# A change to a kernel

A Trainium2 kernel in raw Bass. Each change is traced through the code before it is run; then its result is given, and at the end why.

## The inputs

The reference program's inputs, by name, type and shape:

~~~text
L0_attn_x: float32 [8, 256, 128]
L0_attn_Wq: float32 [1024, 128]
L0_attn_Wk: float32 [1024, 128]
L0_attn_Wv: float32 [2048, 128]
L0_attn_Wb: float32 [16, 128]
L0_attn_Wa: float32 [16, 128]
L0_attn_A_log: float32 [16]
L0_attn_dt_bias: float32 [16]
L0_attn_Wo: float32 [128, 2048]
L0_attn_conv_q: float32 [1024, 4]
L0_attn_conv_k: float32 [1024, 4]
L0_attn_conv_v: float32 [2048, 4]
L0_ffn_weight: float32 [128, 128]
L1_attn_wq: float32 [128, 128]
L1_attn_wk: float32 [32, 128]
L1_attn_wv: float32 [32, 128]
L1_attn_wo: float32 [128, 128]
L1_ffn_Wr: float32 [8, 128]
L1_ffn_Wg: float32 [8, 512, 128]
L1_ffn_Wu: float32 [8, 512, 128]
L1_ffn_Wd: float32 [8, 128, 512]
~~~

## The kernel

This version passes the check below. Parts that the changes do not touch are left out, as marked.

~~~python
import concourse.bass as bass
from concourse import mybir
from contextlib import ExitStack
F32 = mybir.dt.float32
BF16 = mybir.dt.bfloat16
ALU = mybir.AluOpType
ACT = mybir.ActivationFunctionType
AX = mybir.AxisListType
NB, T, D = 8, 256, 128
H, DK, DV = 16, 64, 128
NE, DFF = 8, 512
NP = NB // 2
NT = 16
# ... lines 14 to 16 left out
NN = NP * NG
RK = 10
LAG = 9
NTL = (4 * 128 * 2 + 127 * NE) // 128
NWT = 4
# ... lines 22 to 24 left out
def program(nc, x_d, wqkv_d, conv_d, wab_d, gate_d, wo_d, sgn_d, awq_d, awk_d, awv_d, awo_d,
            wr_d, wall_d, acst_d, ident_d, bmask_d, emask_d, lmask_d, sel_d, reset_d, tri_d, amask_d, disp_d, out_d):
    with ExitStack() as ctx:
# ... lines 28 to 32 left out
        X = sb("X", [128, NT, 128])
# ... lines 34 to 44 left out
        WQ = sb("WQ", [128, 6144])
        wqkv = WQ[:, 0:4096]
        wo = WQ[:, 4096:6144].rearrange("p (h d) -> p h d", h=H)
# ... lines 48 to 51 left out
        CS = SM[:, 5632:5888].rearrange("p (q k h) -> p q k h", q=NP, k=4)
        gate = SM[0:80, 6400:6405]
        EX = SM[:, 0:3072].rearrange("p (i t) -> p i t", i=6)
        ahead = nc.dram_tensor("ahead", (NP, H, 2, 2, 256), F32, kind="Internal").ap()
# ... lines 56 to 69 left out
        scratch = nc.dram_tensor("scratch", (4, 12, 32, 32), F32, kind="Internal").ap()
# ... lines 71 to 74 left out
        vy = sb("vy", [128, 2, 2, 259])
        kc = sb("kc", [128, 2, 512])
        vc = sb("vc", [128, 2, 512])
        et = sb("et", [128, 2, 512])
        qb = sb("qb", [128, 2, 512])
        xT = sb("xnT", [128, 3, 512])
        xn = sb("xn", [128, 4, 128])
        st = sb("st", [128, 2, 40])
        RR = sb("RR", [128, 2, 4, GH])
        KQf = flat(KQ[:, :, :, :, :])
        WT = [KQf[:, 1536 * i:1536 * i + 1536] for i in range(NWT)]
        disp = KQf[:, 6144:6421]
        ahead_of, all_ones, kvs, pidx, kv128 = disp[:, 0:128], disp[:, 128:256], disp[:, 256:272], disp[:, 272:273], disp[:, 273:277]
        W2 = KQf[:, 8192:10240]
        sgn = sb("sgn", [128, 128])
        awq = W2[:, 0:1024].rearrange("p (x c) -> p x c", x=8)
        awk = W2[:, 1024:1280].rearrange("p (x c) -> p x c", x=2)
        awv, wr = W2[:, 1280:1312], W2[:, 1312:1320]
        tri = W2[:, 1320:1448].rearrange("p (t a b) -> p t a b", t=2, a=8)
        amask = W2[:, 1448:1512]
        amaskT = amask.bitcast(BF16)
        awo = W2[:, 1512:2024].rearrange("p (m n) -> p m n", m=4)
        XS = WQ[:, 0:128 * NTL].rearrange("p (k d) -> p k d", d=128)
        XE = WQ[:, 2048:2048 + 128 * NTL]
        YG = WQ[:, 4096:5120].rearrange("p (a t d) -> p a t d", a=2, t=4)
        R01 = WQ[:, 5120:5184].rearrange("p (a t e) -> p a t e", a=2, t=4)
        M01 = WQ[:, 5184:5248].rearrange("p (a t e) -> p a t e", a=2, t=4)
        SEL = WQ[:, 5248:5280].rearrange("p (t e) -> p t e", t=4)
        SL = WQ[:, 5280:5312].rearrange("p (t e) -> p t e", t=4)
        TL, ST8, EN = (WQ[:, o:o + 8] for o in (5312, 5320, 5328))
        SF = WQ[:, 5336:5344].rearrange("p (a t) -> p a t", a=2)
        EK = WQ[:, 5344:5344 + NTL]
        T84 = WQ[:, 5360:5392].rearrange("p (e k) -> p e k", e=8)
        T88 = WQ[:, 5392:5456].rearrange("p (a b) -> p a b", a=8)
        TK8 = WQ[:, 5456:5456 + 8 * NTL].rearrange("p (k e) -> p k e", e=8)
        WAB = WQ[:, 5584:5600].rearrange("p (q a t) -> p q a t", q=2, a=2)
# ... lines 111 to 117 stand in the diff
        Vf, YFf, kyf, vyf = flat(Vt[:, :, :, :, :]), flat(YF[:, :, :]), flat(ky[:, :, :, :]), flat(vy[:, :, :, :])
        PT = [[AMf[:, i * 512:(i + 1) * 512] for i in range(8)], [Vf[:, i * 512:(i + 1) * 512] for i in range(8)]]
        MXP = [SM[:, o:o + 1024].bitcast(BF16).rearrange("p (c x m n) -> p c x m n", c=2, x=2, m=4) for o in (0, 1024)]
        QT = [SM[:, o:o + 1024].bitcast(BF16).rearrange("p (x m t) -> p x m t", x=2, m=4) for o in (2048, 3072)]
        KT = [SM[:, o:o + 256].bitcast(BF16).rearrange("p (x t) -> p x t", x=2) for o in (4096, 4352)]
        VZ = [SM[:, o:o + 256].rearrange("p (c g d) -> p c g d", c=2, g=4) for o in (4608, 4864)]
        kb = [SM[:, 5120:5632], SU[:, 0:512]]
        MXf = [SM[:, o:o + 32] for o in (5632, 5664)]
        MX = [m.rearrange("p (c x m g) -> p c x m g", c=2, x=2, m=4) for m in MXf]
        CT = [flat(U[:, :, :, :]).rearrange("p (c n) -> p c n", c=2), AMf[:, 8192:9216].rearrange("p (c n) -> p c n", c=2)]
        RC = [flat(YP[:, :, :]), YFf[:, 0:512]]
        ab = [[kc[:, i, :] for i in range(2)], [kyf[:, i * 512:i * 512 + 512] for i in range(2)]]
        yb = [[vc[:, i, :] for i in range(2)], [vyf[:, i * 512:i * 512 + 512] for i in range(2)]]
        RG = [et[:, 0, :], et[:, 1, :], qb[:, 0, :], qb[:, 1, :]]
        CMP = flat(XP[:, :, :])[:, 0:256].rearrange("p (t a b) -> p t a b", t=4, a=8)
        CM2 = flat(XP[:, :, :])[:, 256:512].rearrange("p (t a b) -> p t a b", t=4, a=8)
        LG = sb("LG", [128, 4, 8])
        SC = sb("SC", [128, 4, 8])
        S1 = sb("S1", [128, 4])
        CB = sb("CB", [128, 4, 8])
        (l_x, l_id, l_wq, l_cv, l_wgs, l_msk, l_rw, l_as) = (
            sem(f"l_{n}") for n in ("x", "id", "wq", "cv", "wgs", "msk", "rw", "as"))
        l_aw, l_dp = sem("l_aw"), sem("l_dp")
        s_row, s_ring = sem("s_row"), [sem("s_ring0"), sem("s_ring1")]
        s_out = sem("s_out")
        s_set, s_zero, s_gexp = sem("s_set"), sem("s_zero"), sem("s_gexp")
        s_nst, s_nag, s_nvar, s_nrs, s_nxn, s_ntr, s_nxT = (
            sem(f"s_n{n}") for n in ("st", "ag", "var", "rs", "xn", "tr", "xT"))
        s_kproj, s_kcopy, s_ktap, s_kconv, s_ktanh, s_kfin, s_ksq, s_ksel = (
            sem(f"s_k{n}") for n in ("proj", "copy", "tap", "conv", "tanh", "fin", "sq", "sel"))
        s_vproj, s_vcopy, s_vtap, s_vconv, s_vtanh, s_vfin, s_vtr, s_vV = (
            sem(f"s_v{n}") for n in ("proj", "copy", "tap", "conv", "tanh", "fin", "tr", "V"))
# ... lines 150 to 163 left out
        s_rp, s_rd, s_re, s_ps = (sem(f"s_{n}") for n in ("rp", "rd", "re", "ps"))
        s_sb, s_rc = sem("s_sb"), [sem("s_rc0"), sem("s_rc1")]
        s_z, s_sc, s_xl, s_xp, s_xc, s_yc, s_yd, s_yg = (sem(f"s_{n}") for n in ("z", "sc", "xl", "xp", "xc", "yc", "yd", "yg"))
        s_wt = [sem(f"s_wt{i}") for i in range(NWT)]
# ... lines 168 to 194 left out
        ALL = slice(0, 128)
        NORMS = [(a, p, 4 * p, 4, xT[:, p % 3, :]) for a, p in
                 (("l0", 0), ("l0", 1), ("l0", 2), ("sg", 0), ("l0", 3), ("sg", 1), ("sg", 2))]
        NORMS += [("at", 0, 0, 4, xT[:, 2, :]), ("sg", 3, 12, 4, xT[:, 0, :]), ("at", 1, 4, 4, xT[:, 2, :])]
        for p in range(NP):
            NORMS.append(("ex", p, 4 * p, 4, xT[:, (p + 1) % 2, :]))
            if p + 2 < NP:
                NORMS.append(("at", p + 2, 4 * p + 8, 4, xT[:, 2, :]))
        NI = {(a, i): k for k, (a, i, _, _, _) in enumerate(NORMS)}
        GAP = {}
        for p in range(NP):
            if p:
                GAP[NG * p + 2] = ("gates", p)
            if 1 <= p < NP - 1:
                GAP[NG * p + 7] = ("norm", ("l0", p + 1))
            if p < NP - 1:
                GAP[NG * p + 21] = ("norm", ("sg", p))
                GAP[NG * p + 22] = ("signed", p)
        for p in range(1, NP):
            GAP[NG * (p + 1)] = ("sources", p)
        GAP[NN + LAG - 1] = ("norm", ("at", 0))
        assert len(GAP) == 4 * NP - 1
        def gap(s, kind):
            k, v = GAP[s] if s in GAP else (None, None)
            return v if k == kind else None
        GROUPS = [(g, c) for g in range(4) for c in range(2)]
        BSTEPS = [(0, g, 0) for g in range(4)] + [(1, g, m0) for g in range(4) for m0 in (0, 2)]
        STEPS = [("kv", 0)] + [("q", r) for r in range(4)] + [("rest", 0)] + [("max", k) for k in range(12)]
        STEPS += [("rest", 1)] + [("turn", k) for k in range(4)] + [("exp", a) for a in range(6)] + [("sum", 0), ("exp", 6), ("pv", 0)]
        STEPS += [("exp", a) for a in range(7, 12)] + [("sum", 1), ("pv", 1), ("fin", 0)]
        DSTEPS = [(0, g, 0) for g in range(4)] + [(1, g, t) for g in range(4) for t in range(2)]
        SH, NA = 8, 40
# ... lines 227 to 233 stand in the diff
                ITEMS[NA * (p + 1) + 11 + BEHIND["tiles"][p == NP - 1] + k] = (p, k)
        NIT = max(AT["total"]) + 1
        def behind(it, kind):
            return AT[kind][it] if it in AT[kind] else None
        NORM_AT = {NA * q + 33: ("at", q + 1) for q in range(NP - 1)}
        MORE = {NN + LAG: (0, 8), NN + LAG + 1: (8, 10), NN + LAG + 2: (18, 8)}
        DRAIN = 26
        def step(it, ch):
            q, i = (it - SH * ch) // NA, (it - SH * ch) % NA
            return (q,) + STEPS[i] if 0 <= q < NP and i < len(STEPS) else (0, "none", 0)
        USE5 = []
        for it in range(NIT):
            if it in NORM_EX:
                USE5.append(NORM_EX[it])
            if behind(it, "router") is not None:
                USE5.append(("router", behind(it, "router")))
            if behind(it, "count") is not None:
                USE5.append(("places", behind(it, "count")))
            for ch in range(2):
                q, kind, k = step(it, ch)
                if kind in ("kv", "sum", "fin"):
                    USE5.append((kind, 2 * q + ch, k))
            if it in NORM_AT:
                USE5.append(NORM_AT[it])
        def bank5(j):
            return bank[5] if j > 1 else bank[3]
        def bankP(q, ch):
            return bank[6 + ch] if q or ch else bank[2]
        def read5(use):
            if use[0] in ("at", "ex"):
                return s_nxT, NI[use] + 1
# ... lines 265 to 280 left out
        def _(e):
            e.dma_start(X[:, :, :], x_d.rearrange("b (c p) d -> p (b c) d", p=128)).then_inc(l_x, 16)
# ... lines 283 to 317 left out
                    e.wait_ge(s_tt, n)
                for a in range(4):
                    e.wait_ge(s_bo[a], 16 * n + 16)
                    e.dma_start(SU[32 * a:32 * a + 8, 0:1024], scratch[a].rearrange("(m c) r t -> m c (r t)", c=3)[:, 0:2, :]).then_inc(s_bi, 16)
            def weights():
                e.wait_ge(s_gk, 3 * (NN - 2))
                for dst, src in ((flat(awq), awq_d), (flat(awk), awk_d), (awv, awv_d), (wr, wr_d), (flat(tri), tri_d), (amask, amask_d),
                                 (flat(awo), awo_d)):
                    e.dma_start(dst, src).then_inc(l_aw, 16)
            lengths(0)
            for i in range(6):
                spread(0, i)
            e.wait_ge(s_set, NS_SET - 1)
            for k in range(0, NTL, 2):
                m = min(2, NTL - k)
                e.dma_start(xs.rearrange("(p r) d -> p r d", p=128)[:, k:k + m, :],
                            idle[:, 0:256 * m].bitcast(F32).rearrange("p (r d) -> p r d", d=128)).then_inc(s_z, 16)
            for n in range(NN):
                if n + 1 < NN:
                    if (n + 1) % NG == 0: lengths((n + 1) // NG)
                    for i in range(6):
                        spread(n + 1, i)
                blocks(n)
                if n == NN - 3: weights()
            e.wait_ge(s_gk, 3 * NN)
            e.dma_start(disp, disp_d).then_inc(l_dp, 16)
            def rows_in(p):
                e.wait_ge(s_sc, 128 * p + 128)
                e.wait_ge(s_xp, 4 * p)
                for b in range(4):
                    w = min(4, NTL - 4 * b)
                    e.dma_start(XS[:, 4 * b:4 * b + w, :],
# ... lines 350 to 358 stand in the diff
                    e.wait_ge(s_xe, 8 * p + 4 + k + 1)
                    e.dma_start(out_d[t // 2, (t % 2) * 128:(t % 2) * 128 + 128, :], X[:, t, :]).then_inc(s_out, 16)
            rows_in(0)
            for p in range(NP):
                for k in range(NTL):
                    if p + 1 < NP and k == 12: rows_in(p + 1)
                    result(p, k)
                    if p and k == 12: put(p - 1)
            put(NP - 1)
            e.wait_ge(s_out, 16 * NT)
        @block.tensor
        def _(e):
            def norm(key, b, free, value):
                i = NI[key]
                _, _, _, w, _ = NORMS[i]
                e.wait_ge(s_nxn, i + 1)
                if i != 1:
                    e.wait_ge(free, value)
                if i:
                    e.wait_ge(s_nxT, i)
                for k in range(w):
                    ins = e.transpose(b[:, k * 128:(k + 1) * 128], xn[:, k, :], ident[:, :])
                ins.then_inc(s_ntr, 1)
            def gap_wait(s):
                p = gap(s, "gates")
                if p is not None:
                    e.wait_ge(s_gd, 7 * p + 2)
                key = gap(s, "norm")
                if key is not None:
                    e.wait_ge(s_nxT, NI[key] + 1)
                p = gap(s, "signed")
                if p is not None:
# ... lines 391 to 600 left out
            norm(("l0", 0), bank[0], l_x, 16)
            e.wait_ge(l_wq, 16)
            for t in range(NK0):
# ... lines 604 to 611 left out
                if t == 13:
                    norm(("l0", 1), bank[5], s_nxn, 2)
# ... lines 614 to 625 left out
            def att(ch, it):
# ... lines 627 to 630 left out
                if kind == "kv":
                    if q:
                        e.wait_ge(s_dc[ch], 2 * q)
                    elif ch:
                        e.wait_ge(s_gn, NP)
# ... lines 636 to 673 left out
                elif kind == "turn":
# ... lines 675 to 727 left out
            def router(p):
                x = xT[:, (p + 1) % 2, :]
                e.wait_ge(s_nxT, NI["ex", p] + 1)
# ... lines 731 to 746 left out
            def turn(p):
                e.wait_ge(s_xl, 64 * p + 64)
                if p:
                    e.wait_ge(s_rg, NTL * p)
                    e.wait_ge(s_h, NTL * p)
# ... lines 752 to 755 left out
                for b in range(4):
                    for k in range(4 * b, min(4 * b + 4, NTL)):
                        ins = e.transpose(bank[b][:, (k % 4) * 128:(k % 4) * 128 + 128], XS[:, k, :], ident[:, :])
                    ins.then_inc(s_xp, 1)
            def gate_mm(p, k):
                f = NTL * p + k
                if k == 0:
                    e.wait_ge(s_xc, 4 * p + 4)
                e.wait_ge(s_wt[f % NWT], 16 * (f // NWT) + 16)
                if f >= 2:
                    e.wait_ge(s_rg, f - 1)
                for jj in range(4):
                    ins = e.matmul(bank[f % 2][:, jj * 128:jj * 128 + 128], WT[f % NWT][:, jj * 128:jj * 128 + 128],
                                   XE[:, 128 * k:128 * k + 128], start=True, stop=True)
                ins.then_inc(s_g, 1)
            def up_mm(p, k):
                f = NTL * p + k
                if f >= 2:
                    e.wait_ge(s_h, f - 1)
                for jj in range(4):
                    ins = e.matmul(bank[2 + f % 2][:, jj * 128:jj * 128 + 128], WT[f % NWT][:, 512 + jj * 128:640 + jj * 128],
                                   XE[:, 128 * k:128 * k + 128], start=True, stop=True)
                ins.then_inc(s_u, 1)
            def down_mm(p, k, part):
                f = NTL * p + k
                if part[0] == 0:
                    if f:
                        e.wait_ge(s_yc, f)
                    else:
                        e.wait_ge(s_sgx, NP)
                    e.wait_ge(s_h, f + 1)
                for jj in part:
                    ins = e.matmul(bank[4][:, (f % 4) * 128:(f % 4) * 128 + 128], HB[f % 4][:, jj * 128:jj * 128 + 128],
                                   WT[f % NWT][:, 1024 + jj * 128:1152 + jj * 128], start=jj == 0, stop=jj == 3)
                if part[-1] == 3:
                    ins.then_inc(s_dn, 1)
            def expert(p, n):
                k = n // 2
                if n == 2 * NTL:
                    down_mm(p, NTL - 1, range(4))
# ... lines 796 to 801 left out
            def idle_at(it):
                return NA + 39 < it < NA * NP + 8 and it not in ITEMS and behind(it, "turn") is None
            def iteration(it):
                if it in NORM_EX:
                    norm(NORM_EX[it], bank[5], *free5(NORM_EX[it]))
# ... lines 807 to 810 left out
                if behind(it, "turn") is not None:
                    turn(behind(it, "turn"))
# ... lines 813 to 820 left out
                if it in NORM_AT:
                    norm(NORM_AT[it], bank[5], *free5(NORM_AT[it]))
# ... lines 823 to 826 left out
            for s in range(LAG, NN + LAG + 3):
# ... lines 828 to 840 left out
                if gap(s, "norm") is not None: norm(gap(s, "norm"), bank[0], s_vV, 2 * g - 1)
# ... lines 842 to 883 left out
            for it in range(DRAIN, NIT):
                iteration(it)
                if it == DRAIN + 1:
                    norm(("sg", NP - 1), bank[5], s_yfo, NN)
                if it == DRAIN + 3:
                    signed_mm(NP - 1, bank[4], s_x, 8 * NN)
        @block.scalar
        def _(e):
            def norm(key):
                i = NI[key]
                _, _, _, w, home = NORMS[i]
                e.wait_ge(s_ntr, i + 1)
                b = bank[0] if i != 1 and i <= NI["at", 0] else bank[5]
                return e.activation(home[:, 0:w * 128], b[:, 0:w * 128], ACT.Copy).then_inc(s_nxT, 1)
# ... lines 898 to 1000 left out
            norm(("l0", 0))
            e.wait_ge(s_set, NS_SET - 1)
            for t in range(NK0):
# ... lines 1004 to 1014 left out
                if t == 13:
                    norm(("l0", 1))
# ... lines 1017 to 1062 left out
            def relu(p, k):
                f = NTL * p + k
# ... lines 1065 to 1068 left out
            def ycopy(p, k):
                f = NTL * p + k
                e.wait_ge(s_dn, f + 1)
                if p:
                    e.wait_ge(s_yd, 16 * NTL * p)
                e.activation(YS[:, k, :], bank[4][:, (f % 4) * 128:(f % 4) * 128 + 128], ACT.Copy).then_inc(s_yc, 1)
            def expert(p, n):
                k = n // 2
                if n == 2 * NTL:
                    ycopy(p, NTL - 1)
# ... lines 1079 to 1082 left out
            def turn(p):
# ... lines 1084 to 1086 left out
            def iteration(it):
                if it in NORM_EX:
                    norm(NORM_EX[it])
                if behind(it, "turn") is not None:
                    turn(behind(it, "turn"))
# ... lines 1092 to 1098 left out
                if it in NORM_AT:
                    norm(NORM_AT[it])
# ... lines 1101 to 1104 left out
            for s in range(LAG, NN + LAG + 3):
# ... lines 1106 to 1115 left out
                if gap(s, "norm") is not None: norm(gap(s, "norm"))
# ... lines 1117 to 1151 left out
            for it in range(DRAIN, NIT):
                iteration(it)
                if it == DRAIN + 1:
                    norm(("sg", NP - 1))
        @block.vector
        def _(e):
            def norm(key, part=0):
                i = NI[key]
                _, _, t0, w, _ = NORMS[i]
                if part == 2:
                    pass
                elif key[0] == "sg":
                    e.wait_ge(s_x, 8 * NG * (key[1] + 1))
                elif key[0] == "at":
                    e.wait_ge(s_sgx, key[1] + 1)
                s = st[:, i % 2, :]
                st6, mv, rs = (s[:, o:o + k * 4].rearrange("p (k w) -> p k w", k=4) for o, k in ((0, 6), (24, 2), (32, 2)))
                if part < 2:
                    for k in range(w):
                        ins = e.bn_stats(st6[:, k, :], X[:, t0 + k, :])
                    ins.then_inc(s_nst, 1)
                if part == 1:
                    return
                e.wait_ge(s_nst, i + 1)
                for k in range(w):
                    ins = e.bn_aggr(mv[:, k, :], st6[:, k, :])
                ins.then_inc(s_nag, 1)
                e.wait_ge(s_nag, i + 1)
                e.tensor_scalar(rs[:, 0:w, 0], mv[:, 0:w, 1], 1e-5, None, ALU.add).then_inc(s_nvar, 1)
            def norm2(key):
# ... lines 1182 to 1190 left out
                if key == ("ex", NP - 1):
                    e.wait_ge(s_sc, 128 * (NP - 1))
                for k in range(w):
                    ins = e.tensor_scalar(xn[:, k, :], X[:, t0 + k, :], mv[:, k, 0:1], rs[:, k, 0:1], ALU.subtract, ALU.mult)
# ... lines 1195 to 1199 left out
            def tap(c, y, ct, s_c, v, k):
                if k:
                    e.wait_ge(s_c, 3 * v + k)
                e.scalar_tensor_tensor(c, y[:, :, k:k + 256], conv[:, ct, k:k + 1], c, ALU.mult, ALU.add).then_inc(s_c, 1)
# ... lines 1204 to 1209 left out
            def kfin(t):
# ... lines 1211 to 1214 left out
                e.scalar_tensor_tensor(KQ[:, m % RK, :, t % 2, :], ky_of(t)[:, :, 3:259], 1.0, k2(t), ALU.add, ALU.mult).then_inc(s_kfin, 1)
# ... lines 1216 to 1220 left out
            def vfin(v):
                e.wait_ge(s_vtanh, v + 1)
                e.scalar_tensor_tensor(v2(v), vy[:, v % 2, :, 3:259], 1.0, v2(v), ALU.add, ALU.mult).then_inc(s_vfin, 1)
            def gates1(p):
                e.wait_ge(s_gab, 2 * p + 2)
                b = bank[0 if p else 2]
                e.tensor_scalar(gx, b[0:80, :], gate[:, 1:2], None, ALU.add).then_inc(s_gd, 1)
                e.tensor_copy(gB, b[96:112, :]).then_inc(s_gd, 1)
            def gates2(p, k):
                d = 7 * p
                if k == 0:
                    e.wait_ge(s_ga, 6 * p + 6)
                    e.scalar_tensor_tensor(gl, gx, 0.0, gl, ALU.max, ALU.add).then_inc(s_gd, 1)
# ... lines 1234 to 1236 left out
                elif k == 2:
                    e.wait_ge(s_gd, d + 4)
                    e.tensor_tensor_scan(gc, reset, gl, 0.0, ALU.mult, ALU.add).then_inc(s_gd, 1)
# ... lines 1240 to 1242 left out
                else:
                    e.wait_ge(s_gd, d + 6)
                    e.scalar_tensor_tensor(gc[32:48, :], gl[32:48, :], 0.6931471805599453, gc[32:48, :], ALU.add, ALU.add).then_inc(s_gd, 1)
# ... lines 1246 to 1251 left out
            def lengths2(p):
                e.wait_ge(s_gl, p + 1)
                e.wait_ge(s_gd, 7 * p + 7)
                e.scalar_tensor_tensor(gn, gn, -0.5, gc, ALU.mult, ALU.add).then_inc(s_gs, 1)
            def am(n, i):
                q = 6 * n + i
                part, hh = i // 2, i % 2
                AM = AMt[:, n % 3]
                if part < 2:
                    dst = AM[:, hh, part, :].rearrange("p (c n) -> p c n", c=3)[:, 0:3:2, :]
# ... lines 1262 to 1266 left out
                e.wait_ge(s_gk, 3 * n + part + 1)
# ... lines 1268 to 1302 left out
            def rms(n):
# ... lines 1304 to 1308 left out
                e.tensor_scalar(RR[:, 0, :, :], ST[:, :, 0].rearrange("p (h t) -> p t h", h=GH), 1.0 / 128, 1e-6,
                                ALU.mult, ALU.add).then_inc(s_r1, 1)
            def wout(n, hh):
# ... lines 1312 to 1315 left out
                for k in range(4):
# ... lines 1317 to 1319 left out
                    e.scalar_tensor_tensor(X[:, t, :], wbank(n, hh)[:, k * 128:(k + 1) * 128], RR[:, 1, k, hh:hh + 1], X[:, t, :],
                                           ALU.mult, ALU.add).then_inc(s_x, 1)
            def signed(p, b):
                e.wait_ge(s_sgp, p + 1)
                e.tensor_tensor(X[:, 4 * p:4 * p + 4, :], X[:, 4 * p:4 * p + 4, :], b[:, :].rearrange("p (t n) -> p t n", t=4),
                                ALU.add).then_inc(s_sgx, 1)
# ... lines 1326 to 1328 left out
            norm(("l0", 0))
# ... lines 1330 to 1339 left out
            for t in range(NK0):
# ... lines 1341 to 1349 left out
                if t == 6:
                    norm(("l0", 1))
# ... lines 1352 to 1362 left out
            def split1(q, ch, i):
# ... lines 1364 to 1367 left out
                e.scalar_tensor_tensor(yb[ch][f % 2], ab[ch][f % 2].bitcast(BF16)[:, 0:512], acst[:, c:c + 1], src,
                                       ALU.mult, ALU.add).then_inc(s_ay[ch], 1)
            def split2(q, ch, i):
# ... lines 1371 to 1378 left out
                e.scalar_tensor_tensor(dst, ab[ch][f % 2].bitcast(BF16)[:, 512:1024], acst[:, c + 1:c + 2], yb[ch][f % 2],
                                       ALU.mult, ALU.add).then_inc(s_ad[ch], 1)
# ... lines 1381 to 1393 left out
            def att(ch, it):
# ... lines 1395 to 1397 left out
                if kind == "kv":
# ... lines 1399 to 1404 left out
                    e.tensor_tensor(kb[ch], b[:, :], acst[:, 4:5].to_broadcast([128, 512]), ALU.add).then_inc(s_akb[ch], 1)
# ... lines 1406 to 1413 left out
                elif kind == "max":
# ... lines 1415 to 1417 left out
                    e.tensor_reduce(MX[ch][:, c, g // 2, m0:m0 + per, g % 2], b[:, :].rearrange("p (m t) -> p m t", m=per),
                                    AX.X, ALU.max).then_inc(s_bx[ch], 1)
                    if k == 11:
                        top(q, ch)
                elif kind == "turn":
                    e.wait_ge(s_ct[ch], 4 * q + k + 1)
                    q3 = QT[ch][:, k // 2, 2 * (k % 2):2 * (k % 2) + 2, :].rearrange("p m t -> p (m t)")
                    e.tensor_tensor(q3, q3, b[:, :], ALU.add).then_inc(s_cq[ch], 1)
# ... lines 1426 to 1438 left out
                elif kind == "fin":
                    e.wait_ge(s_eo[ch], q + 1)
                    e.tensor_tensor(X[:, 2 * j:2 * j + 2, :], X[:, 2 * j:2 * j + 2, :], b5[:, 0:256].rearrange("p (t n) -> p t n", t=2),
                                    ALU.add).then_inc(s_b5, 1)
            def router(p):
# ... lines 1444 to 1449 left out
                e.tensor_reduce(S1[:, :], LG[:, :, :], AX.X, ALU.max).then_inc(s_rd, 1)
                e.wait_ge(s_rd, a + 2)
                e.tensor_tensor(LG[:, :, :], LG[:, :, :], S1[:, :].unsqueeze(2).to_broadcast([128, 4, 8]), ALU.subtract).then_inc(s_rd, 1)
            def shares(p):
# ... lines 1454 to 1456 left out
                e.tensor_reduce(S1[:, :], SC[:, :, :], AX.X, ALU.add).then_inc(s_rd, 1)
# ... lines 1458 to 1470 left out
                    e.tensor_tensor(CMP[:, t], CMP[:, t], tri[:, 0], ALU.mult)
                    ins = e.tensor_tensor(CM2[:, t], CM2[:, t], tri[:, 1], ALU.mult)
                ins.then_inc(s_rd, 1)
            def best(p):
                a, C = ND * p, CB[:, :, :]
                e.wait_ge(s_rd, a + 8)
                e.tensor_tensor(CMP, CMP, CM2, ALU.add).then_inc(s_rd, 1)
                e.wait_ge(s_rd, a + 9)
                e.tensor_reduce(C, CMP, AX.X, ALU.add).then_inc(s_rd, 1)
                e.wait_ge(s_rd, a + 10)
                e.tensor_scalar(R01[:, 0], C, 0.0, None, ALU.is_equal)
                e.tensor_scalar(R01[:, 1], C, 1.0, None, ALU.is_equal)
                e.tensor_scalar(SEL, C, 1.5, None, ALU.is_lt).then_inc(s_rd, 1)
            def places(p):
                a = ND * p
                pos = bank[5][:, 0:32].rearrange("p (t e) -> p t e", t=4)
                e.wait_ge(s_ps, p + 1)
                e.tensor_tensor(T84, bank[5][:, 32:40].unsqueeze(2).to_broadcast([128, 8, 4]),
                                kv128.unsqueeze(1).to_broadcast([128, 8, 4]), ALU.is_gt).then_inc(s_rd, 1)
                e.wait_ge(s_rd, a + 12)
                e.tensor_reduce(TL, T84, AX.X, ALU.add).then_inc(s_rd, 1)
                e.wait_ge(s_rd, a + 13)
                e.tensor_tensor(T88, TL.unsqueeze(1).to_broadcast([128, 8, 8]), tri[:, 0], ALU.mult).then_inc(s_rd, 1)
                e.wait_ge(s_rd, a + 14)
                e.tensor_reduce(ST8, T88, AX.X, ALU.add).then_inc(s_rd, 1)
                e.wait_ge(s_rd, a + 15)
                e.tensor_tensor(EN, ST8, TL, ALU.add).then_inc(s_rd, 1)
                e.scalar_tensor_tensor(SL, ST8.unsqueeze(1).to_broadcast([128, 4, 8]), 128.0, pos, ALU.mult, ALU.add).then_inc(s_rd, 1)
            def rows(p):
                a = ND * p
                e.wait_ge(s_rd, a + 17)
                e.tensor_tensor(M01, R01, SL.unsqueeze(1).to_broadcast([128, 2, 4, 8]), ALU.mult).then_inc(s_rd, 1)
                e.wait_ge(s_rd, a + 18)
                e.tensor_reduce(SF, M01, AX.X, ALU.add).then_inc(s_rd, 1)
                e.wait_ge(s_rd, a + 19)
                e.tensor_copy(SLOT[:, p % 2], SF).then_inc(s_rd, 1)
                e.tensor_tensor(TK8, EN.unsqueeze(1).to_broadcast([128, NTL, 8]),
                                kvs[:, 0:NTL].unsqueeze(2).to_broadcast([128, NTL, 8]), ALU.is_le).then_inc(s_rd, 1)
                e.wait_ge(s_rd, a + 21)
                e.tensor_reduce(EK, TK8, AX.X, ALU.add).then_inc(s_rd, 1)
                e.wait_ge(s_rd, a + 22)
                e.tensor_scalar(EK, EK, NE - 1.0, 128.0, ALU.min, ALU.mult).then_inc(s_rd, 1)
                e.wait_ge(s_rd, a + 23)
                e.tensor_scalar(EK, EK, pidx, None, ALU.add).then_inc(s_rd, 1)
                e.wait_ge(s_rd, a + 24)
                e.tensor_copy(ROW[:, p % 2, 0:NTL], EK).then_inc(s_rd, 1)
            def mixture(p):
                a, C = ND * p, CB[:, :, :]
                e.wait_ge(s_rd, a + 11)
                e.tensor_tensor(C, SEL, SC[:, :, :], ALU.mult).then_inc(s_rd, 1)
                e.wait_ge(s_rd, a + 26)
                e.tensor_reduce(S1[:, :], C, AX.X, ALU.add).then_inc(s_rd, 1)
                e.wait_ge(s_rd, a + 27)
                e.tensor_scalar(S1[:, :], S1[:, :], 1.1920928955078125e-07, None, ALU.add).then_inc(s_rd, 1)
                e.wait_ge(s_rd, a + 28)
                e.reciprocal(S1[:, :], S1[:, :]).then_inc(s_rd, 1)
                e.wait_ge(s_rd, a + 29)
                e.tensor_tensor(C, C, S1[:, :].unsqueeze(2).to_broadcast([128, 4, 8]), ALU.mult).then_inc(s_rd, 1)
                e.wait_ge(s_rd, a + 30)
                e.tensor_tensor(M01, R01, C.unsqueeze(1).to_broadcast([128, 2, 4, 8]), ALU.mult).then_inc(s_rd, 1)
                e.wait_ge(s_rd, a + 31)
                e.tensor_reduce(WAB[:, p % 2], M01, AX.X, ALU.add).then_inc(s_rd, 1)
            def turn(p):
                for b in range(2, 4):
                    w = 128 * min(4, NTL - 4 * b)
                    e.wait_ge(s_xp, 4 * p + b + 1)
                    e.tensor_copy(XE[:, 512 * b:512 * b + w], bank[b][:, 0:w]).then_inc(s_xc, 1)
            def hidden(p, k):
                f = NTL * p + k
                e.wait_ge(s_rg, f + 1)
                e.wait_ge(s_u, f + 1)
                if f >= 4:
                    e.wait_ge(s_dn, f - 3)
                e.tensor_tensor(HB[f % 4], bank[2 + f % 2][:, :], RG[f % 4], ALU.mult).then_inc(s_h, 1)
            def total(p):
                e.wait_ge(s_yg, 128 * p + 128)
                for a in range(2):
                    for k in range(4):
                        if a:
                            e.wait_ge(s_xe, 8 * p + k + 1)
                        t = 4 * p + k
                        e.scalar_tensor_tensor(X[:, t, :], YG[:, a, k, :], WAB[:, p % 2, a, k:k + 1], X[:, t, :],
                                               ALU.mult, ALU.add).then_inc(s_xe, 1)
            def iteration(it):
                if it + 3 in NORM_EX:
                    p = NORM_EX[it + 3][1]
                    for ch in range(2):
                        e.wait_ge(*read5(("fin", 2 * p + ch, 0)))
                    norm(("ex", p))
                if it + 1 in NORM_EX:
                    norm2(NORM_EX[it + 1])
                if it + 5 in NORM_AT:
                    norm(NORM_AT[it + 5])
                if it + 2 in NORM_AT:
                    norm2(NORM_AT[it + 2])
                att(0, it)
                for kind, step_of in (("router", router), ("shares", shares), ("ranks", ranks), ("best", best),
                                      ("places", places), ("rows", rows), ("mixture", mixture)):
                    if behind(it, kind) is not None:
                        step_of(behind(it, kind))
                if behind(it, "turn") is not None:
                    turn(behind(it, "turn"))
                if it in ITEMS and ITEMS[it][1] % 2 and ITEMS[it][1] < 2 * NTL:
                    hidden(ITEMS[it][0], ITEMS[it][1] // 2)
                att(1, it)
                if behind(it, "total") is not None:
                    total(behind(it, "total"))
            def more(s, k):
                first, n = MORE[s] if s in MORE else (0, 0)
                if k < n:
                    iteration(first + k)
            e.wait_ge(l_as, 32)
            STEP_AT = {3: (0,), 4: (1,), 5: (2,), 6: (3,), 7: (4,)}
            for s in range(LAG, NN + LAG + 3):
                g, i, j, w = s - LAG, s - LAG - 1, s - LAG - 2, s - LAG - 3
                has_k, has_g, has_i, has_j, has_w = LAG < s < NN, 0 <= g < NN, 0 <= i < NN, 0 <= j < NN, w >= 0
                has_p = LAG <= s < NN - 1
# ... lines 1588 to 1617 left out
                if gap(s + 1, "norm") is not None: norm2(gap(s + 1, "norm"))
# ... lines 1619 to 1631 left out
                if gap(s + 2, "norm") is not None: norm(gap(s + 2, "norm"))
# ... lines 1633 to 1638 left out
            norm(("sg", NP - 1))
            for it in range(DRAIN, NIT):
                iteration(it)
                if it == DRAIN:
                    norm2(("sg", NP - 1))
                if it == DRAIN + 3:
                    signed(NP - 1, bank[4])
        @block.gpsimd
        def _(e):
            def norm(key):
                i = NI[key]
                _, _, _, w, _ = NORMS[i]
                rs = st[:, i % 2, 32:40].rearrange("p (k w) -> p k w", k=4)
                e.wait_ge(s_nvar, i + 1)
                if i:
                    e.wait_ge(s_nrs, i)
                e.tensor_tensor(rs[:, 0:w, 0], rs[:, 0:w, 0], nh[:, 0:w], ALU.pow).then_inc(s_nrs, 1)
            e.wait_ge(s_set, 2)
            norm(("l0", 0))
# ... lines 1658 to 1676 left out
                                    ALU.subtract).then_inc(s_su, 1)
            def masks(n):
                em = emask[:, :].rearrange("p (k t) -> p k t", k=2)
                for i in range(6):
                    e.wait_ge(s_ring[i // 4], (64 if i < 4 else 32) * (n + 1))
                    if i < 4:
                        x = EX[:, i, :].rearrange("p (k t) -> p k t", k=2)[:, :, 0:128]
                        e.tensor_tensor(x, x, em, ALU.add).then_inc(s_mk, 1)
                    else:
                        x = EX[:, i, :].rearrange("p (b k t) -> p b k t", b=2, k=2)
                        e.tensor_tensor(x, x, em.unsqueeze(1).to_broadcast([128, 2, 2, 128]), ALU.add).then_inc(s_mk, 1)
            norm(("l0", 1))
            masks(0)
            for s in range(LAG, NN + LAG + 3):
                g, w = s - LAG, s - LAG - 3
                if gap(s + 1, "norm") is not None:
                    norm(gap(s + 1, "norm"))
                if w >= 0:
                    e.wait_ge(s_r1, w + 1)
                    if w:
                        e.wait_ge(s_x, 8 * w)
                    e.tensor_tensor(RR[:, 1, :, :], RR[:, 0, :, :], nh[:, :].rearrange("p (t h) -> p t h", t=4), ALU.pow).then_inc(s_r2, 1)
                if g == NN - 1:
                    e.wait_ge(s_exp, 6 * NN)
                    e.memset(SM[:, 0:2048], 0.0).then_inc(s_one, 1)
                    e.memset(SM[:, 4608:5120], 0.0).then_inc(s_one, 1)
                if g + 1 < NN: masks(g + 1)
                if g < NN: substitute(g)
            e.wait_ge(s_r2, NN)
            def scatter(p, tokens):
                e.wait_ge(s_rd, ND * p + 20)
                e.wait_ge(s_z, 16 * ((NTL + 1) // 2))
                e.wait_ge(s_xl, 64 * p)
                for t in tokens:
                    for a in range(2):
                        e.indirect_dma_start(out=xs, out_offset=bass.IndirectOffsetOnAxis(ap=SLOT[:, p % 2, a, t:t + 1], axis=0),
                                             in_=xn[:, t, :], in_offset=None).then_inc(s_sc, 16)
            def weights(p, tiles):
                e.wait_ge(s_rd, ND * p + 25)
                for k in tiles:
                    f = NTL * p + k
                    if f >= NWT:
                        e.wait_ge(s_dn, f - NWT + 1)
                    else:
# ... lines 1721 to 1755 stand in the diff
    from concourse import mybir as _mybir
    from concourse.bass_utils import run_bass_kernel_spmd as _run
    i = {k: np.asarray(v) for k, v in inputs.items()}
    c = np.ascontiguousarray
    f4 = np.float32
    r = np.arange(128)
    arrays = {
        "x": i["L0_attn_x"],
        "wqkv": np.concatenate([i["L0_attn_Wq"].T, i["L0_attn_Wk"].T, i["L0_attn_Wv"].T], axis=1),
        "conv": np.concatenate([i["L0_attn_conv_q"], i["L0_attn_conv_k"], i["L0_attn_conv_v"]]).reshape(32, 128, 4).transpose(1, 0, 2),
        "wo": i["L0_attn_Wo"].T.reshape(16, 128, 128).transpose(1, 0, 2),
        "sgn": i["L0_ffn_weight"].T,
        "awq": i["L1_attn_wq"].T.reshape(128, 2, 2, 4, 8).transpose(0, 1, 3, 2, 4).reshape(128, 128),
        "awk": i["L1_attn_wk"].T,
        "awv": i["L1_attn_wv"].T,
        "wr": i["L1_ffn_Wr"].T,
        "wall": np.concatenate([i["L1_ffn_Wg"].transpose(0, 2, 1), i["L1_ffn_Wu"].transpose(0, 2, 1),
                                i["L1_ffn_Wd"].transpose(0, 2, 1).reshape(8, 4, 128, 128).transpose(0, 2, 1, 3).reshape(8, 128, 512)],
                               axis=2).reshape(1024, 1536),
    }
    s, t = r[:, None], r[None, :]
    lm = np.zeros((128, 6, 64), f4)
    for lv in range(6):
        m = 1 << lv
        a, b = (s % 64) // m, t[:, :64] // m
        lm[:, lv, :] = (a % 2 == 1) & (b == a - 1)
    lm[:, 0, :] = (s % 2 == 0) & (t[:, :64] == s % 64 + 1)
    sel = (np.arange(30)[None, :] - 14 == s // 64).astype(f4)
    wab = np.zeros((128, 96), f4)
    gate = np.zeros((80, 3), f4)
    for o, sign in ((0, 1), (32, -1), (64, -1)):
        wab[:, o:o + 16] = i["L0_attn_Wa"].T
        gate[o:o + 16] = np.stack([i["L0_attn_A_log"], i["L0_attn_dt_bias"], np.full(16, sign, f4)], axis=1)
# ... lines 1789 to 1793 left out
    part = np.array([[0, 0, 1, 0, 2, 1], [0, 1, 0, 2, 0, 1]])
    acst = np.zeros((128, 5), f4)
    for k in range(96):
        row = 64 * (k // 48) + k % 48
        for side in range(2):
            j = part[side, k % 48 // 8]
            acst[row, 2 * side:2 * side + 2] = [-1.0 * (j >= 1), -1.0 * (j >= 2)]
    acst[[48, 49, 50, 112, 113, 114], 4] = 1
    arrays |= {
# ... lines 1803 to 1805 left out
        "emask": np.concatenate([np.where(t <= s, f4(-1e30), f4(0)), np.where(t < s, f4(-1e30), f4(0))], axis=1),
# ... lines 1807 to 1811 left out
        "disp": np.concatenate([s < t, np.ones((128, 128)), np.broadcast_to(np.arange(16), (128, 16)), s,
                                np.broadcast_to(128 * np.arange(4), (128, 4))], axis=1).astype(f4),
# ... lines 1814 to 1829 left out
    args = [nc.dram_tensor(k, v.shape, _mybir.dt.from_np(v.dtype), kind="ExternalInput").ap() for k, v in arrays.items()]
    out = nc.dram_tensor("out_0_dram", (NB, T, D), _mybir.dt.float32, kind="ExternalOutput").ap()
# ... lines 1832 to 1834 left out
~~~

## The check

Each version is built for the chip and then run in the instruction-level simulator with its race detector on. The run must end, and the outputs must be finite and agree with the reference within bounds. A version can fail by a data race, a semaphore race, a deadlock, NaN or inf, wrong values, a read of memory that it has not written, or a refusal by the build. The simulator fills memory that was never written with NaN and refuses most reads of bytes that still belong to an earlier tile.

## Change 1, to the kernel above

~~~diff
--- before.py
+++ after.py
@@ -111,7 +111,7 @@
         SLOT = WQ[:, 5600:5616].bitcast(mybir.dt.int32).rearrange("p (q a t) -> p q a t", q=2, a=2)
         ROW = WQ[:, 5616:5648].bitcast(mybir.dt.int32).rearrange("p (q k) -> p q k", q=2)
         xs = nc.dram_tensor("xs", (128 * NTL, 128), F32, kind="Internal").ap()
-        ys = nc.dram_tensor("ys", (128 * NTL, 128), F32, kind="Internal").ap()
+        ys = [nc.dram_tensor(f"ys{i}", (128 * NTL, 128), F32, kind="Internal").ap() for i in range(2)]
         AMf = flat(AMt[:, :, :, :, :])
         HB = [AMf[:, 4096 + i * 512:4608 + i * 512] for i in range(4)]
         YS = AMf[:, 6144:6144 + 128 * NTL].rearrange("p (k d) -> p k d", d=128)
@@ -227,7 +227,7 @@
         ITEMS = {}
         NORM_EX = {NA * (p + 1) + 11: ("ex", p) for p in range(NP)}
         BEHIND = {"router": (1, 1), "shares": (3, 2), "ranks": (4, 3), "best": (5, 4), "count": (7, 5), "places": (8, 6),
-                  "rows": (9, 7), "mixture": (10, 8), "turn": (27, 19), "tiles": (28, 20), "total": (85, 52)}
+                  "rows": (9, 7), "mixture": (10, 8), "turn": (27, 19), "tiles": (28, 20), "total": (88, 52)}
         AT = {kind: {NA * (p + 1) + 11 + BEHIND[kind][p == NP - 1]: p for p in range(NP)} for kind in BEHIND}
         for p in range(NP):
             for k in range(2 * NTL + 1):
@@ -350,9 +350,9 @@
                                 xs[512 * b:512 * b + 128 * w, :].rearrange("(k s) d -> s k d", s=128)).then_inc(s_xl, 16)
             def result(p, k):
                 e.wait_ge(s_yc, NTL * p + k + 1)
-                if k == 0:
-                    e.wait_ge(s_yg, 128 * p)
-                e.dma_start(ys[128 * k:128 * k + 128, :], YS[:, k, :]).then_inc(s_yd, 16)
+                if k == 0 and p >= 2:
+                    e.wait_ge(s_yg, 128 * (p - 1))
+                e.dma_start(ys[p % 2][128 * k:128 * k + 128, :], YS[:, k, :]).then_inc(s_yd, 16)
             def put(p):
                 for k in range(4):
                     t = 4 * p + k
@@ -1721,35 +1721,35 @@
                         e.wait_ge(s_gk, 3 * NN)
                     e.indirect_dma_start(out=WT[f % NWT], out_offset=None, in_=wall_d,
                                          in_offset=bass.IndirectOffsetOnAxis(ap=ROW[:, p % 2, k:k + 1], axis=0)).then_inc(s_wt[f % NWT], 16)
-            def back(p):
+            def back(p, parts):
                 e.wait_ge(s_yd, 16 * NTL * (p + 1))
                 if p:
                     e.wait_ge(s_xe, 8 * p)
-                for a in range(2):
-                    for t in range(4):
-                        e.indirect_dma_start(out=YG[:, a, t, :], out_offset=None, in_=ys,
-                                             in_offset=bass.IndirectOffsetOnAxis(ap=SLOT[:, p % 2, a, t:t + 1], axis=0)).then_inc(s_yg, 16)
+                for part in parts:
+                    a, t = part // 4, part % 4
+                    e.indirect_dma_start(out=YG[:, a, t, :], out_offset=None, in_=ys[p % 2],
+                                         in_offset=bass.IndirectOffsetOnAxis(ap=SLOT[:, p % 2, a, t:t + 1], axis=0)).then_inc(s_yg, 16)
             for key in (("sg", NP - 1), ("at", 1)):
                 norm(key)
             norm(("ex", 0))
             scatter(0, range(4))
+            weights(0, range(1))
             for p in range(NP):
-                weights(p, range(0, NWT))
+                weights(p, range(1, NWT))
                 if p + 2 < NP: norm(("at", p + 2))
-                if p and p < NP - 1: back(p - 1)
-                weights(p, range(NWT, 7))
-                if p == NP - 1: back(p - 1)
-                if p + 1 < NP: norm(("ex", p + 1))
-                if p == NP - 2:
-                    weights(p, range(7, 12))
-                    scatter(p + 1, range(2))
-                    weights(p, range(12, 13))
-                    scatter(p + 1, range(2, 4))
-                    weights(p, range(13, NTL))
-                else:
-                    weights(p, range(7, NTL))
-                    if p + 1 < NP: scatter(p + 1, range(4))
-            back(NP - 1)
+                for k in range(NWT, 12):
+                    if k == 7 and p + 1 < NP: norm(("ex", p + 1))
+                    weights(p, [k])
+                    if p: back(p - 1, [k - NWT])
+                weights(p, [12])
+                for k in range(3):
+                    if p + 1 < NP: scatter(p + 1, [k])
+                    if k < 2:
+                        weights(p, [13 + k])
+                if p + 1 < NP:
+                    weights(p + 1, [0])
+                    scatter(p + 1, [3])
+            back(NP - 1, range(8))
 def kernel(**inputs):
     import numpy as np
     import concourse.bacc as _bacc
~~~

### Trace

1. The hunks, in order.
   - `ys` becomes a list of two DRAM tensors.
   - `BEHIND["total"][0]` goes from 85 to 88, so the vector queue runs `total(p)` three iterations later for p < 3.
   - `result` writes `ys[p % 2]`, and waits `s_yg >= 128*(p-1)` only from p = 2.
   - `back(p, parts)` issues chosen gathers into `YG` from `ys[p % 2]` through `SLOT[:, p % 2]`.
   - The gpsimd loop interleaves `weights`, `back` and `scatter`. Tile 0's weights for the next p now come before its last scatter.

2. Constants. `NTL = (4*128*2 + 127*8)//128 = 2040//128 = 15`, with NP = 4, NWT = 4 and NA = 40. `NORM_EX` lies at 51, 91, 131 and 171. Items start at 79, 119, 159 and, for the last p (offset 20), at 191. `total` now lies at 51+88 = 139, 91+88 = 179, 131+88 = 219 and 171+52 = 223. Before the change the first three were 136, 176 and 216.

3. Are all weights issued once, in order? For p = 0 tile 0 comes before the loop, then 1..3, 4..11 and 12. The `range(3)` loop adds 13 and 14, and `weights(p + 1, [0])` supplies f = 15. For p = 3 the same loop still reaches 13 and 14. Each `f` appears once, so the ring on `f % NWT` keeps its order. The trips k = 4..11 give back parts 0..7, all eight, and the final `back(NP - 1, range(8))` gives the last eight. The counts 128p of `s_yg` are kept.

4. Could `weights(1,[0])` before `scatter(1,[3])` deadlock? It waits `s_rd >= ND+25`, which `rows(1)` raises at 91+9 = 100, and `s_dn >= 15-4+1 = 12`, which is tile 11 of p = 0. Neither needs scatter 3. The sync queue holds `rows_in(1)` before `result(0,12)`, but tensor work up to tile 11 needs no result of this p: `ycopy(0,k)` waits only on `s_dn`. The chain moves on.

5. Could `back(0,[0])` block the weights? It waits `s_yd >= 240`, that is all of `result(0, ...)`. Those follow `rows_in(1)`, whose scatters stand earlier in the gpsimd queue. For p > 0 it waits `s_xe >= 8*p`. In the p = 2 trip `back(1, ...)` needs `s_xe >= 8`, from `total(0)` at 139, while p = 2 items start at 159. No cycle is found.

6. Does `total(0)` at 139 wait on something later than itself? It needs `s_yg >= 128`. The eighth gather follows `weights(1,[11])`, f = 26, which waits `s_dn >= 23`. Tile 7 of p = 1 ends its down product by about n = 17, iteration 136. That lies before 139, which appears to be the reason for 88. The same margin holds at 179 (176) and 219 (208).

7. Is `ys` safe? `result(2,0)` writes `ys[0]` after `s_yg >= 128`, so the gathers of p = 0 are complete. `result(3,0)` waits 256. Each `back(p)` waits for all `s_yd` of its p. Closed by `e.wait_ge(s_yg, 128 * (p - 1))`.

8. The later `total` needs its other operands to survive. `WAB[:, p % 2]` is rewritten by `mixture(p+2)`, and `SLOT[:, p % 2]`, read by the gathers, by `rows(p+2)`. For p = 0 the rewriters are `rows(2)` at 131+9 = 140 and `mixture(2)` at 131+10 = 141, both after `total(0)` at 139. The `SLOT` rewrite is in order: `total(0)` waits `s_yg >= 128` on the vector queue first.

9. For p = 1 the rewriters belong to the last p, with the second offsets: `rows(3)` at 171+7 = 178 and `mixture(3)` at 171+8 = 179. `total(1)` is at 179. Previously `total(1)` at 176 preceded both; its `e.wait_ge(s_yg, 128 * p + 128)` held the vector queue until the gathers of `back(1)` had landed.

10. What now orders `e.tensor_copy(SLOT[:, p % 2], SF)` in `rows(3)` after the gathers of `back(1)`? `rows` waits only on `s_rd`. The gathers read `SLOT[:, 1, a, t:t + 1]` as offsets. They are issued in the p = 2 trip beside f = 34..41; the last follows `weights(2,[11])`, whose wait is `s_dn >= 38`, met at about iteration 176.

11. Could another wait supply the order?
   - `norm2` for `("ex", 3)` waits `s_sc >= 384`, raised by scatters issued in the p = 1 trip, before these gathers.
   - The gpsimd norm for `("ex", 3)` stands at k = 7, before `back(1,[3])`, so it covers at most the issue of parts 0..2, not their completion.
   - The weights of f = 41, issued before part 7, are first needed at 159+22 = 181, and those of f = 42 at 183, after 178.
   - `hidden` at 176 handles f = 38 and waits `s_dn >= 35`, which does not cover the last gathers.
   - `total(0)` gave only `s_yg >= 128`.

   The sync queue's `s_yg` wait for 256 comes in `result(3,0)`, much later. Some vector lines are left out, but the printed `places` and `rows`, and the placement of `total`, show no ordering wait. The Trainium skill's page on the architecture says engines run in parallel and synchronize only through semaphores. The vector write of `SLOT[:, 1]` and the DMA offset reads are therefore unordered: a data race.

12. The same shift also breaks `WAB`. In iteration 179 the vector code runs the kinds loop, with `mixture(3)`, before `att(1, it)` and `total(1)`. `mixture(3)` writes `WAB[:, 1]`, and `total(1)` then reads `WAB[:, 1, a, k:k+1]`. It scales the expert outputs of p = 1 by the shares of p = 3. This is finite and wrong on every schedule.

13. Remaining places. `total(2)` at 219 precedes `total(3)` at 223, and no later `rows` or `mixture` exists. YG reuse is closed by `e.wait_ge(s_xe, 8 * p)`. The indirect operands are of the same kinds as before.

14. Weighing. Two faults come from `total` moving from 176 to 179. The `SLOT` overwrite at 178 is met first, and a race detector sees it whatever the timing, since no semaphore orders it. The `WAB` overwrite at 179 is certain too. The forecast is a data race on `SLOT`, with wrong values as the second possibility.

Verdict before the run: it fails with a data race (chance of passing: 4 in 100).

### Result

The version failed with a data race.

~~~text
RaceCondition: Single-core race (core 0)
WRITE(WQ) without proper synchronization with prior op READ(WQ) that updates s_yg to 208, but this WRITE only waited on s_yg >= 192.
Prior Instruction I-21059 :  PL DMACopy out=[dt.float32@WQ_set+4608:[[6144, 128], [1, 128]]] in=[dt.float32@ys1_set:[[128, 1920], [1, 128]], dt.int32@WQ_set+5612:[[6144, 128], [1, 1]], R[Pool_last_index_21057]] queue=qPoolDynamic mode=Copy oob_is_err=True cce_op=AluOpType.bypass single_packet=False ant_dge_precooked=False  update:S[s_yg]+=16
Current Instruction I-18139 : DVE TensorCopy wait:S[s_rd]>=115 out=[dt.int32@WQ_set+5608:[[6144, 128], [1, 8]]] in=[dt.float32@WQ_set+5336:[[6144, 128], [1, 8]]]  update:S[s_rd]++1
~~~

## Trying a fix

Steps 9 to 12 found it: the WRITE is `rows(3)` (115 = 32*3+19, column 5608); the READ, column 5612, is part 4 of `back(1)`, gather 13 (208 = 13*16). `total(1)`, whose wait is 256, must precede 178, also saving `WAB`; 86 puts it at 177, past step 11's 176.

~~~diff
--- before.py
+++ after.py
@@ -228,5 +228,5 @@
         NORM_EX = {NA * (p + 1) + 11: ("ex", p) for p in range(NP)}
         BEHIND = {"router": (1, 1), "shares": (3, 2), "ranks": (4, 3), "best": (5, 4), "count": (7, 5), "places": (8, 6),
-                  "rows": (9, 7), "mixture": (10, 8), "turn": (27, 19), "tiles": (28, 20), "total": (88, 52)}
+                  "rows": (9, 7), "mixture": (10, 8), "turn": (27, 19), "tiles": (28, 20), "total": (86, 52)}
         AT = {kind: {NA * (p + 1) + 11 + BEHIND[kind][p == NP - 1]: p for p in range(NP)} for kind in BEHIND}
         for p in range(NP):
~~~

`total` falls at 137, 177 and 217. At 177 the vector queue waits for all 256 of `s_yg` and reads `WAB[:, 1]` before `rows(3)` and `mixture(3)` write. The risk is a deadlock: the eighth gather needs `s_dn >= 38`, likely raised in tensor iteration 176, leaving one iteration of margin; at 137 the last down product is likely in 136. A second race that the first hid is possible but less likely. Chance of passing: 82 in 100.

The patched version passed the check.

The run confirms that `total` at 137, 177 and 217 closes the race and that no deadlock or second race shows; the patched version was not run on a chip. It cures both the `SLOT` and the `WAB` fault by putting `total(1)` and its `s_yg` wait ahead of `rows(3)` and `mixture(3)`. It gives up two of the three iterations of delay for p < 3 and keeps the split `ys` and the interleaving. The try's tensor iterations rested on left-out lines, as its "likely" says.

## Why change 1 failed

Engines order each other only by semaphores, the Trainium skill's architecture page states. Offsets that a DMA still has to read may be overwritten only behind a wait or an explicit drain that shows the read is done, such as a wait on the DMA's completion. In the passing kernel `total(1)` at 176 was that wait: `e.wait_ge(s_yg, 128 * p + 128)` held the vector queue ahead of `rows(3)`. The same place kept `WAB[:, 1]` until it had been used.

The 192 is likely indirect. `hidden` for f = 38 at 176 waits `s_u`, which rests on the weights of f = 38, and the Pool queue issues those after part 3 and before part 4.

A chip could be harmed by the failing version: a gather of p = 1 may read the slot numbers of p = 3. There `mixture(3)` also overwrites `WAB[:, 1]` before `total(1)` in iteration 179; no run showed that fault alone.

The trace in hindsight. Steps 9 to 11 decided it: `rows(3)` at 178, `total(1)` at 179, and no wait that covers the last gathers of `back(1)`.

Step 5 is false in "Those follow `rows_in(1)`": only `result(0, 12)` to `result(0, 14)` do, and k = 0 to 11 come earlier.

Step 11 leaves out that `hidden` at 176 also waits `s_u`, which reaches the weights of f = 38, issued after part 3. Part 4 is the first gather not covered, so by the message the step's "unordered" holds only from part 4 on.

Step 6's "about n = 17" rested on left-out lines; the pass of the patched version, with `total(1)` at 177, agrees with it. The step's "same margin" is false for 219: from 208 it is eleven iterations, not three. The pass of the patched version also answers the deadlock questions of steps 4 and 5 for this order.

To carry over. When a consumer that waits on DMA completion is moved later in a queue, list the writers it now falls behind and check whether its wait was what kept them off the buffers the DMA reads, and off its own operands. Here a two-deep buffer set a latest place for the consumer: before iteration 178.
